# A change to a kernel

A Trainium2 kernel in Tile for eight cores. Each change is traced through the code before it is run; then its result is given, and at the end why.

## The inputs

From the reference program:

~~~python
kernel_name = 'mk_sandwich_d1_jaxref_r8_1c8e9f'
_drawn_inputs = setup_float32
def setup_float32(seed: int=0):
    np.random.seed(seed)
    _w = jnp.asarray
    def _L0_attn_setup():
        import jax, jax.numpy as jnp
        import numpy as np
        import math
        D_MODEL = 256
        N_HEADS = 16
        D_HEAD = 128
        BATCH = 2
        SEQ = 256
        key = jax.random.key(0)
        ks = jax.random.split(key, 5)
        std = 0.02
        x = jax.random.normal(ks[0], (BATCH, SEQ, D_MODEL), dtype=jnp.float32)
        W_Q = std * jax.random.normal(ks[1], (N_HEADS, D_HEAD, D_MODEL), dtype=jnp.float32)
        W_K = std * jax.random.normal(ks[2], (N_HEADS, D_HEAD, D_MODEL), dtype=jnp.float32)
        W_V = std * jax.random.normal(ks[3], (N_HEADS, D_HEAD, D_MODEL), dtype=jnp.float32)
        W_O = std * jax.random.normal(ks[4], (N_HEADS, D_MODEL, D_HEAD), dtype=jnp.float32)
        return {'x': x, 'W_Q': W_Q, 'W_K': W_K, 'W_V': W_V, 'W_O': W_O}
    _L0_attn_in = _L0_attn_setup()
    def _L0_ffn_setup():
        import jax, jax.numpy as jnp
        import numpy as np
        TOP_K = 8
        key = jax.random.key(0)
        k1, k2, k3 = jax.random.split(key, 3)
        B, S, H, E = (4, 512, 256, 64)
        hidden_states = jax.random.normal(k1, (B, S, H), dtype=jnp.float32)
        router_weight = jax.random.normal(k2, (E, H), dtype=jnp.float32)
        router_bias = jnp.zeros((E,), dtype=jnp.float32)
        expert_bias = jax.random.normal(k3, (E, H), dtype=jnp.float32) * 0.1
        return {'hidden_states': hidden_states, 'router_weight': router_weight, 'router_bias': router_bias, 'expert_bias': expert_bias}
    _L0_ffn_in = _L0_ffn_setup()
    _d = {'L0_attn_x': _L0_attn_in['x'], 'L0_attn_W_Q': _L0_attn_in['W_Q'], 'L0_attn_W_K': _L0_attn_in['W_K'], 'L0_attn_W_V': _L0_attn_in['W_V'], 'L0_attn_W_O': _L0_attn_in['W_O'], 'L0_ffn_router_weight': _L0_ffn_in['router_weight'], 'L0_ffn_router_bias': _L0_ffn_in['router_bias'], 'L0_ffn_expert_bias': _L0_ffn_in['expert_bias']}
    _x0 = _d['L0_attn_x']
    _d['L0_attn_x'] = jax.random.normal(jax.random.fold_in(jax.random.key(0), 1), (4, 256, 256), dtype=_x0.dtype)
    del _x0
    return _d
def setup_float32(seed=0):
    import zlib
    import numpy as np
    out = dict(_drawn_inputs(seed))
    spreads = {'L0_ffn_router_bias': (0.0, 0.1)}
    factors = {}
    for name, (base, spread) in spreads.items():
        noise = np.random.default_rng([zlib.crc32(name.encode()), seed]).standard_normal(out[name].shape)
        drawn = base * np.exp(spread * noise) if base else spread * noise
        out[name] = jnp.asarray(drawn.astype(out[name].dtype))
    for name, factor in factors.items():
        out[name] = (out[name] * factor).astype(out[name].dtype)
    return out
def setup_inputs():
    return {k: jnp.asarray(v).astype(jnp.bfloat16) for k, v in setup_float32(0).items()}
~~~

## The kernel

This version passes the check below.

~~~python
import math
import concourse.bass as bass
from concourse import mybir
from concourse.bass import Dst, RemoteDMATransfer
from concourse.kernels.custom_comms.operand import get_peer_info
from concourse.libnrt import ArmIdentity
from concourse.masks import make_identity
FP32 = mybir.dt.float32
BF16 = mybir.dt.bfloat16
ACT = mybir.ActivationFunctionType
ALU = mybir.AluOpType
AX = mybir.AxisListType
EPS = 1e-5
N_ARMS = 128
def input_shard_spec():
    return {
        "L0_attn_x": ("core_a", None, None),
        "L0_attn_W_Q": (("core_b", "hbm"), None, None),
        "L0_attn_W_K": (("core_b", "hbm"), None, None),
        "L0_attn_W_V": (("core_b", "hbm"), None, None),
        "L0_attn_W_O": (("core_b", "hbm"), None, None),
    }
def peers_of(arm):
    base = arm.logical - arm.logical % 8
    by_logical = {}
    for k in range(N_ARMS):
        a = ArmIdentity(k, n=N_ARMS)
        by_logical[a.logical] = a
    return [get_peer_info(arm.pa, by_logical[base + r].pa) for r in range(8)]
def split_mask(masks, per):
    free = 0xFFFF
    out = [0] * len(masks)
    for i in sorted(range(len(masks)), key=lambda i: bin(masks[i]).count("1")):
        got = 0
        for e in range(16):
            if got < per and (free & masks[i]) >> e & 1:
                out[i] |= 1 << e
                free &= ~(1 << e)
                got += 1
        assert got == per
    return out
ORDER = (
    "bn0.D bn1.D ag0.D ag1.D rs0.A ap0.D ap1.D w.34 Tx0.P.01 Tx1.P Ex01.D Ex00.A w.4 qk3.P.2 "
    "bn2.D bn3.D qk1.P.3 Eqk3.A ag2.D ag3.D qk2.P.4 Eqk1.D rs1.A v0.P.5 Eqk2.A ap2.D ka0.P.6 "
    "S1.P.1 ap3.D Ev0.A Tx2.P.02 S2.P.3 M10.D Tx3.P S3.P.4 Ek0.A M20.D v1.P.5 X10.A Ex11.D "
    "M30.D qa0.P.6 X20.A moe.D X30.A Eq0.D mae.D Ev1.A M11.D w.5 S0.P.2 cee.G M21.D X11.A "
    "Ex10.D M00.D X21.A w.5 v3.P.6 R1.D M31.D N11.G X00.A mox.D qk5.P.1 Ev3.A N10.D max.D "
    "M01.D v2.P.5 X31.A cex.G R2.D Eqk5.D qk4.P.3 Ev2.A R3.D qk7.P.0 N20.D X01.A N30.D mow.D "
    "N21.G S5.P.4 Eqk4.A N31.D qk6.P.6 R0.D M50.D Eqk7.A N00.D S4.P.2 M51.D N01.G C3.P.1 "
    "X50.A C2.P.5 M40.D S7.P.3 E3.D Eqk6.A Txo.P.0 M41.D C1.P.4 V3.P.1 X51.A E2.D C0.P.6 E1.D "
    "S6.P.2 Z3.A V2.P.5 E0.D X40.A V1.P.4 R5.D M60.D V0.P.1 N51.D Z1.A Z2.D Z0.A M61.D X41.A "
    "w.4 O0.P.6 Exo.D O1.P X60.A R4.D O2.P M70.D N41.G O3.P N40.D X61.A M71.D g00.D X70.A "
    "R6.D N50.D g01.A N61.D w.6 C4.P.4 X71.A N60.D C5.P.5 sn0.G R70.D E4.D C6.P.1 E5.A N70.D "
    "R71.D w.1 V4.P.2 maw.D E6.A C70.P.0 N71.D cew.G V5.P.3 Z4.D E70.A C71.P.6 V6.P.4 Z5.A "
    "E71.D O4.P.51 Z6.D V70.P.0 O5.P Z70.A V71.P.2 O6.P Z71.A O70.P Twr.P.3 g10.A O71.P Ewr.A "
    "sn10.G g11.A w.2 raw.P.6 sn11.G Eraw.A "
)
def kernel(tc, ins, outs):
    nc = tc.nc
    x, out = ins["L0_attn_x"], outs[0]
    wq, wk, wv, wo = (ins["L0_attn_W_" + n] for n in "QKVO")
    wr, rb, eb = ins["L0_ffn_router_weight"], ins["L0_ffn_router_bias"], ins["L0_ffn_expert_bias"]
    H, T, scale = 4, 4, 1.0 / math.sqrt(128.0)
    E_ = mybir.EngineType
    with (
        tc.sbuf_pool(name="cst", bufs=1) as cst,
        tc.sbuf_pool(name="wrk", bufs=8) as wrk,
        tc.sbuf_pool(name="sml", bufs=8) as sml,
        tc.psum_pool(name="ps", bufs=2) as ps,
        tc.manual_schedule(engines={E_.PE, E_.Activation, E_.DVE, E_.Pool, E_.SP}),
    ):
        xr = cst.tile([128, T, 256], BF16, name="xr")
        xf = x.rearrange("b s d -> (b s) d")
        xl = xf.rearrange("(t p) d -> p t d", p=128)
        qT, kT, vT = (cst.tile([128, 2, 512], BF16, name=n) for n in ("qT", "kT", "vT"))
        oT = cst.tile([128, 1, 1024], BF16, name="oT")
        wr_sb = cst.tile([64, 256], BF16, name="wr_sb")
        eb_sb = cst.tile([64, 256], BF16, name="eb_sb")
        rb_sb = cst.tile([128, 64], BF16, name="rb_sb")
        xo = cst.tile([128, 256], BF16, name="xo")
        nc.sync.dma_start(out=xr[:, 0], in_=xl[:, 0])
        nc.scalar.dma_start(out=xr[:, 1], in_=xl[:, 1])
        nc.scalar.preload_act_table_set("natural_log_exp_and_others")
        nc.sync.dma_start_transpose(out=qT[:], in_=wq.rearrange("h e d -> (h e) d"))
        nc.sync.dma_start_transpose(out=kT[:], in_=wk.rearrange("h e d -> (h e) d"))
        nc.sync.dma_start(out=xr[:, 2:4], in_=xl[:, 2:4])
        nc.sync.dma_start_transpose(out=vT[:], in_=wv.rearrange("h e d -> (h e) d"))
        nc.sync.dma_start_transpose(out=oT[:], in_=wo.rearrange("h d e -> (h d) e"))
        nc.sync.dma_start(out=wr_sb[:], in_=wr[:, :])
        nc.sync.dma_start(out=eb_sb[:], in_=eb[:, :])
        nc.sync.dma_start(out=rb_sb[:], in_=rb[:].unsqueeze(0).to_broadcast([128, 64]))
        pid = nc.sync.partition_id()
        xv = xf.rearrange("(t q r) d -> q t r d", q=4, r=32)
        nc.sync.dma_start(
            out=xo[:], in_=xv[bass.ds(pid % 4, 1)].rearrange("q t r d -> (q t) r d"))
        epst = cst.tile([128, 1], FP32, name="epst")
        nc.vector.memset(epst[:], EPS)
        ident = cst.tile([128, 128], BF16, name="ident")
        make_identity(nc, ident[:])
        mask = cst.tile([128, 256], FP32, name="mask")
        nc.gpsimd.memset(mask[:], 0.0)
        nc.gpsimd.affine_select(
            out=mask[:, 128:256], in_=mask[:, 128:256], compare_op=ALU.is_ge, fill=-1e9,
            base=0, pattern=[[-1, 128]], channel_multiplier=1)
        identf = cst.tile([128, 128], FP32, name="identf")
        nc.gpsimd.tensor_copy(identf[:], ident[:])
        recv = cst.tile([128, 4, 256], BF16, name="recv")
        fin = [cst.tile([128, 4, 256], BF16, name="fin%d" % a) for a in range(2)]
        for a in range(2):
            nc.gpsimd.memset(fin[a][:], 0.0)
        with tc.collective(
            replica_groups=[list(range(8))], shared_outs=[recv[:], fin[0][:], fin[1][:]], sems=4
        ) as cc:
            sem_b = [cc.sems[0], cc.sems[1]]
            sem_f = [cc.sems[2], cc.sems[3]]
            def bank(k, dt=FP32):
                return ps.tile(
                    [128, 512 if dt == FP32 else 1024], dt, name="bank%d" % k, tag="bank%d" % k, bufs=1)
            def copy(eng, dst, src):
                (nc.scalar.copy if eng == "A" else nc.vector.tensor_copy)(dst, src)
            def moments(src, rows, name):
                s6 = sml.tile([rows, 6], FP32, name="s6" + name)
                nc.vector.bn_stats(s6[:], src)
                m2 = cst.tile([rows, 2], FP32, name="m2" + name)
                nc.vector.bn_aggr(m2[:], s6[:])
                return m2
            xn = cst.tile([128, T, 256], BF16, name="xn")
            xT = [cst.tile([128, 2, 256], BF16, name="xT%d" % b) for b in range(2)]
            mv = [cst.tile([128, 2, 2], FP32, name="mv%d" % b) for b in range(2)]
            rstd = [cst.tile([128, 2], FP32, name="rstd%d" % b) for b in range(2)]
            stage = [[cst.tile([128, 256], BF16, name="stage%d%d" % (b, t)) for t in range(2)]
                     for b in range(2)]
            wrc = cst.tile([64, 256], FP32, name="wrc")
            ebc = cst.tile([64, 256], BF16, name="ebc")
            xoc = cst.tile([128, 256], FP32, name="xoc")
            wrT = cst.tile([128, 2, 64], FP32, name="wrT")
            xoT = cst.tile([128, 2, 128], FP32, name="xoT")
            raw_xo = cst.tile([128, 64], FP32, name="raw_xo")
            vxe = cst.tile([128, 1], FP32, name="vxe")
            U = 2 * H
            B = {}
            W = {}
            ops = {}
            def op(name):
                def reg(f):
                    ops[name] = f
                    return f
                return reg
            def evac(dst, src):
                return lambda e: copy(e, dst() if callable(dst) else dst, src())
            def ln(b):
                s6 = {}
                for t in range(2):
                    i = 2 * b + t
                    @op("bn%d" % i)
                    def _(e, i=i):
                        s6[i] = sml.tile([128, 6], FP32, name="st")
                        nc.vector.bn_stats(s6[i][:], xr[:, i])
                    @op("ag%d" % i)
                    def _(e, i=i, t=t):
                        nc.vector.bn_aggr(mv[b][:, t], s6[i][:])
                    @op("ap%d" % i)
                    def _(e, i=i, t=t):
                        nc.vector.tensor_scalar(
                            xn[:, i], xr[:, i], mv[b][:, t, 0:1], rstd[b][:, t:t + 1],
                            op0=ALU.subtract, op1=ALU.mult)
                    @op("Tx%d" % i)
                    def _(e, *banks, i=i, t=t):
                        if t == 0:
                            B["x%d" % b] = [bank(k, BF16) for k in banks]
                        for c in range(2):
                            nc.tensor.transpose(
                                B["x%d" % b][c][:, t * 128:(t + 1) * 128],
                                xn[:, i, c * 128:(c + 1) * 128], ident[:])
                @op("rs%d" % b)
                def _(e):
                    lnv = sml.tile([128, 2], FP32, name="lnv")
                    nc.scalar.activation(lnv[:], mv[b][:, :, 1], ACT.Ln, bias=epst[:])
                    nc.scalar.activation(rstd[b][:], lnv[:], ACT.Exp, scale=-0.5)
                for c in range(2):
                    ops["Ex%d%d" % (b, c)] = evac(xT[b][:, c], lambda c=c: B["x%d" % b][c][:, 0:256])
            def attention(u):
                b, h = divmod(u, H)
                q = wrk.tile([128, 2, 256], BF16, name="qk")
                P = [wrk.tile([128, 128 * (i + 1)], BF16, name="P%d" % i) for i in range(2)]
                N = [wrk.tile([128, 128 * (i + 1)], BF16, name="N%d" % i) for i in range(2)]
                S = [wrk.tile([128, 128 * (i + 1)], FP32, name="S%d" % i) for i in range(2)]
                nm = [sml.tile([128, 1], FP32, name="nm%d" % i) for i in range(2)]
                sm = sml.tile([128, 2], FP32, name="sm")
                rs = sml.tile([128, 2], FP32, name="rs")
                PT = wrk.tile([128, 384], BF16, name="PT")
                z = wrk.tile([128, 256], BF16, name="z")
                def project(p, n):
                    for c in range(2):
                        nc.tensor.matmul(
                            p, (qT, kT)[n][:, c, h * 128:(h + 1) * 128], xT[b][:, c],
                            start=c == 0, stop=c == 1)
                @op("qk%d" % u)
                def _(e, k):
                    p = B["qk%d" % u] = bank(k)
                    for n in range(2):
                        project(p[:, n * 256:(n + 1) * 256], n)
                ops["Eqk%d" % u] = evac(q.rearrange("p n s -> p (n s)"), lambda: B["qk%d" % u][:])
                for n in range(2):
                    @op("%sa%d" % ("qk"[n], u))
                    def _(e, k, n=n):
                        p = B["%s%d" % ("qk"[n], u)] = bank(k)
                        project(p[:, 0:256], n)
                    ops["E%s%d" % ("qk"[n], u)] = evac(
                        q[:, n], lambda n=n: B["%s%d" % ("qk"[n], u)][:, 0:256])
                @op("S%d" % u)
                def _(e, k):
                    p = B["S%d" % u] = bank(k)
                    nc.tensor.matmul(
                        p[:, 0:128], q[:, 0, 0:128], q[:, 1, 0:128], start=True, stop=True)
                    nc.tensor.matmul(p[:, 128:384], q[:, 0, 128:256], q[:, 1], start=True, stop=True)
                def softmax(i, n):
                    @op("M%d%d" % (u, i))
                    def _(e):
                        nc.vector.tensor_tensor_reduce(
                            S[i][:], B["S%d" % u][:, i * 128:i * 128 + n], mask[:, 256 - n:256],
                            -scale, 3e38, op0=ALU.add, op1=ALU.min, accum_out=nm[i][:])
                    @op("X%d%d" % (u, i))
                    def _(e):
                        nc.scalar.activation(
                            P[i][:], S[i][:], ACT.Exp, bias=nm[i][:], scale=-1.0,
                            accum_out=sm[:, i:i + 1])
                    @op("R%d%d" % (u, i))
                    def _(e):
                        nc.vector.reciprocal(rs[:, i:i + 1], sm[:, i:i + 1])
                    @op("N%d%d" % (u, i))
                    def _(e):
                        (nc.gpsimd if e == "G" else nc.vector).tensor_scalar(
                            N[i][:], P[i][:], rs[:, i:i + 1], None, op0=ALU.mult)
                softmax(0, 128)
                softmax(1, 256)
                @op("R%d" % u)
                def _(e):
                    nc.vector.reciprocal(rs[:], sm[:])
                blocks = [N[0][:], N[1][:, 0:128], N[1][:, 128:256]]
                def to_T(key, lo, hi):
                    def f(e, k):
                        p = B[key] = bank(k, BF16)
                        for i in range(lo, hi):
                            nc.tensor.transpose(
                                p[:, (i - lo) * 128:(i - lo + 1) * 128], blocks[i], ident[:])
                    ops["C" + key] = f
                    ops["E" + key] = evac(
                        PT[:, lo * 128:hi * 128], lambda: B[key][:, 0:(hi - lo) * 128])
                to_T("%d" % u, 0, 3)
                to_T("%d0" % u, 0, 1)
                to_T("%d1" % u, 1, 3)
                def v(t):
                    return W["v%d" % (2 * b + t)][:, h * 128:(h + 1) * 128]
                @op("V%d" % u)
                def _(e, k):
                    p = B["V%d" % u] = bank(k)
                    nc.tensor.matmul(p[:, 0:256], v(0), PT[:, 0:256], start=True, stop=False)
                    nc.tensor.matmul(p[:, 128:256], v(1), PT[:, 256:384], start=False, stop=True)
                ops["Z%d" % u] = evac(z[:], lambda: B["V%d" % u][:, 0:256])
                for t in range(2):
                    @op("V%d%d" % (u, t))
                    def _(e, k, t=t):
                        p = B["V%d%d" % (u, t)] = bank(k)[:, 0:128]
                        for j in range(t + 1):
                            nc.tensor.matmul(
                                p, v(j), PT[:, (t + j) * 128:(t + j + 1) * 128],
                                start=j == 0, stop=j == t)
                    ops["Z%d%d" % (u, t)] = evac(
                        z[:, t * 128:(t + 1) * 128], lambda t=t: B["V%d%d" % (u, t)])
                def out_proj(t):
                    nc.tensor.matmul(
                        B["o%d" % b][t], z[:, t * 128:(t + 1) * 128],
                        oT[:, 0, h * 256:(h + 1) * 256],
                        start=h == 0 and (b == 1 or t == 0), stop=h == H - 1,
                        skip_group_check=True)
                @op("O%d" % u)
                def _(e, *banks):
                    if banks:
                        p = [bank(k) for k in banks]
                        B["o%d" % b] = [p[0][:, 0:256], p[1][:, 0:256] if b else p[0][:, 256:512]]
                    for t in range(2):
                        out_proj(t)
                for t in range(2):
                    ops["O%d%d" % (u, t)] = lambda e, t=t: out_proj(t)
            for b in range(2):
                ln(b)
            for u in range(U):
                attention(u)
            for t in range(4):
                W["v%d" % t] = wrk.tile([128, 512], BF16, name="v")
                @op("v%d" % t)
                def _(e, k, t=t):
                    p = B["v%d" % t] = bank(k)
                    for c in range(2):
                        nc.tensor.matmul(
                            p[:], xT[t // 2][:, c, t % 2 * 128:(t % 2 + 1) * 128], vT[:, c],
                            start=c == 0, stop=c == 1)
                ops["Ev%d" % t] = evac(W["v%d" % t][:], lambda t=t: B["v%d" % t][:])
            def send(b, tiles):
                per = 2 if len(tiles) == 2 else 4
                for arm in tc.SwitchCoreId([E_.Pool], n=N_ARMS):
                    pe = peers_of(arm)
                    rank = arm.logical % 8
                    g, hg = rank // 4 * 4, rank % 4
                    masks = split_mask([pe[g + r].peer_dma_mask for r in range(4) for _ in tiles], per)
                    cc.remote_dma_fused([
                        RemoteDMATransfer(
                            dma_engine_mask=masks[r * len(tiles) + j],
                            src=stage[b][t][32 * r:32 * r + 32],
                            dst=Dst(recv[32 * (2 * b + t):32 * (2 * b + t) + 32, hg],
                                    rid=pe[g + r].peer_routing_id,
                                    pnc=pe[g + r].peer_pid, write_sem=sem_b[b].sem))
                        for r in range(4) for j, t in enumerate(tiles)])
            for b in range(2):
                for t in range(2):
                    ops["g%d%d" % (b, t)] = evac(stage[b][t][:], lambda b=b, t=t: B["o%d" % b][t])
            ops["sn0"] = lambda e: send(0, [0, 1])
            ops["sn10"] = lambda e: send(1, [0])
            ops["sn11"] = lambda e: send(1, [1])
            M2 = {}
            def centre(key, dst, src, rows):
                s6 = {}
                @op("mo" + key)
                def _(e):
                    s6[0] = sml.tile([rows, 6], FP32, name="s6" + key)
                    nc.vector.bn_stats(s6[0][:], src[:])
                @op("ma" + key)
                def _(e):
                    M2[key] = cst.tile([rows, 2], FP32, name="m2" + key)
                    nc.vector.bn_aggr(M2[key][:], s6[0][:])
                @op("ce" + key)
                def _(e):
                    nc.gpsimd.tensor_scalar(dst[:], src[:], M2[key][:, 0:1], None, op0=ALU.subtract)
                    if key == "x":
                        nc.gpsimd.tensor_scalar(
                            vxe[:], M2["x"][:, 1:2], 1.0 + EPS, None, op0=ALU.add)
            centre("w", wrc, wr_sb, 64)
            centre("x", xoc, xo, 128)
            centre("e", ebc, eb_sb, 64)
            @op("Twr")
            def _(e, k):
                p = B["wr"] = bank(k)
                for c in range(2):
                    nc.tensor.transpose(
                        p[:, c * 64:(c + 1) * 64], wrc[:, c * 128:(c + 1) * 128], identf[0:64, 0:64])
            ops["Ewr"] = evac(wrT.rearrange("p c e -> p (c e)"), lambda: B["wr"][:, 0:128])
            @op("Txo")
            def _(e, k):
                p = B["xo"] = bank(k, BF16)
                for c in range(2):
                    nc.tensor.transpose(
                        p[:, c * 128:(c + 1) * 128], xo[:, c * 128:(c + 1) * 128], ident[:])
            ops["Exo"] = evac(xoT.rearrange("p c e -> p (c e)"), lambda: B["xo"][:, 0:256])
            @op("raw")
            def _(e, k):
                p = B["raw"] = bank(k)
                for c in range(2):
                    nc.tensor.matmul(
                        p[:, 0:64], xoT[:, c], wrT[:, c], start=c == 0, stop=c == 1)
            ops["Eraw"] = evac(raw_xo[:], lambda: B["raw"][:, 0:64])
            warm = bank(7)[:, 0:128]
            def warm_up(n):
                for _ in range(n):
                    nc.tensor.matmul(warm, ident[:], ident[:], start=True, stop=True)
            for token in ORDER.split():
                name, eng, *banks = token.split(".")
                if name == "w":
                    warm_up(int(eng))
                else:
                    ops[name](eng, *[int(k) for k in "".join(banks)])
            mxo = M2["x"]
            warm_up(14)
            for b in range(2):
                cc.wait_inc(sem_b[b], 16 + 16 * b, acquire=[recv[:]])
            pa = bank(0)[:, 0:256]
            for r in range(4):
                nc.tensor.matmul(pa, ident[:], recv[:, r], start=r == 0, stop=r == 3)
            paT = [bank(1 + c)[:, 0:128] for c in range(2)]
            for c in range(2):
                for r in range(4):
                    nc.tensor.matmul(
                        paT[c], recv[:, r, c * 128:(c + 1) * 128], ident[:],
                        start=r == 0, stop=r == 3)
            def tiny(name):
                return sml.tile([128, 1], FP32, name=name)
            def rsqrt(v, name, bias, scale=1.0):
                l1 = tiny("l" + name)
                nc.scalar.activation(l1[:], v, ACT.Ln, bias=bias, scale=scale)
                r1 = tiny("r" + name)
                nc.scalar.activation(r1[:], l1[:], ACT.Exp, scale=-0.5)
                return r1
            ma = moments(pa, 128, "a")
            paTs = cst.tile([128, 256], FP32, name="paTs")
            for c in range(2):
                nc.scalar.copy(paTs[:, c * 128:(c + 1) * 128], paT[c])
            r = rsqrt(ma[:, 1:2], "a", epst[:])
            junk = cst.tile([128, 256], FP32, name="junk")
            cov2 = tiny("cov2")
            nc.vector.tensor_tensor_reduce(
                junk[:], pa, xoc[:], 2.0 / 256, 0.0, op0=ALU.mult, op1=ALU.add, accum_out=cov2[:])
            A = cst.tile([128, 256], FP32, name="A")
            v1 = tiny("v1")
            nc.vector.scalar_tensor_tensor(
                v1[:], r[:], -EPS, cov2[:], op0=ALU.mult, op1=ALU.add)
            nc.vector.scalar_tensor_tensor(
                A[:], pa, r[:], xo[:], op0=ALU.mult, op1=ALU.add)
            r1 = rsqrt(v1[:], "b", vxe[:], r[:])
            raw = bank(3)
            for c in range(2):
                nc.tensor.matmul(
                    raw[:, 0:64], paTs[:, c * 128:(c + 1) * 128], wrT[:, c],
                    start=c == 0, stop=c == 1)
            warm_up(24)
            L1 = cst.tile([128, 64], FP32, name="L1")
            nc.vector.scalar_tensor_tensor(
                L1[:], raw[:, 0:64], r[:], raw_xo[:], op0=ALU.mult, op1=ALU.add)
            L = cst.tile([128, 64], FP32, name="L")
            nc.vector.scalar_tensor_tensor(
                L[:], L1[:], r1[:], rb_sb[:], op0=ALU.mult, op1=ALU.add)
            nmx = tiny("nmx")
            nc.vector.tensor_reduce(nmx[:], L[:], axis=AX.X, op=ALU.max, negate=True)
            top = cst.tile([128, 8], FP32, name="top")
            nc.vector.max(top[:], L[:])
            e = cst.tile([128, 64], FP32, name="e")
            Z = tiny("Z")
            nc.scalar.activation(e[:], L[:], ACT.Exp, bias=nmx[:], accum_out=Z[:])
            c1 = tiny("c1")
            nc.vector.tensor_scalar(
                c1[:], ma[:, 0:1], r[:], mxo[:, 0:1], op0=ALU.mult, op1=ALU.add)
            Xn = cst.tile([128, 256], BF16, name="Xn")
            nc.scalar.activation(Xn[:], A[:], ACT.Identity, bias=c1[:], scale=-1.0)
            R = cst.tile([128, 64], FP32, name="R")
            nc.vector.match_replace(R[:], top[:], L[:], -3e38)
            em = cst.tile([128, 64], BF16, name="em")
            sw = tiny("sw")
            nc.vector.scalar_tensor_tensor(
                em[:], R[:], -2.9e38, e[:], op0=ALU.is_le, op1=ALU.mult, accum_out=sw[:])
            sn = tiny("sn")
            nc.vector.tensor_scalar(sn[:], sw[:], r1[:], -1.0, op0=ALU.mult, op1=ALU.mult)
            dg = cst.tile([128, 128], BF16, name="dg")
            nc.vector.tensor_scalar(dg[:], ident[:], sn[:], None, op0=ALU.mult)
            pwT = bank(4, BF16)[0:64, 0:128]
            nc.tensor.transpose(pwT, em[:], ident[:])
            emT = cst.tile([64, 128], BF16, name="emT")
            nc.scalar.copy(emT[:], pwT)
            pf = bank(5)[:, 0:256]
            nc.tensor.matmul(pf, dg[:], Xn[:], start=True, stop=False)
            nc.tensor.matmul(pf, emT[:], ebc[:], start=False, stop=True)
            z2 = tiny("z2")
            nc.vector.tensor_scalar(z2[:], Z[:], Z[:], EPS, op0=ALU.mult, op1=ALU.mult)
            mr = tiny("mr")
            nc.vector.tensor_mul(mr[:], ma[:, 0:1], r[:])
            B = cst.tile([128, 256], FP32, name="B")
            nc.vector.tensor_scalar(B[:], A[:], mr[:], None, op0=ALU.subtract)
            ss = tiny("ss")
            sq = cst.tile([128, 256], FP32, name="sq")
            nc.scalar.activation(sq[:], pf, ACT.Square, accum_out=ss[:])
            rf = rsqrt(ss[:], "f", z2[:], 1.0 / 256)
            y = cst.tile([128, 256], BF16, name="y")
            nc.vector.scalar_tensor_tensor(
                y[:], pf, rf[:], B[:], op0=ALU.mult, op1=ALU.add)
            for arm in tc.SwitchCoreId([E_.Pool], n=N_ARMS):
                pe = peers_of(arm)
                rank = arm.logical % 8
                a, hg = rank // 4, rank % 4
                per = 4 if a == 0 else 2
                masks = split_mask([pe[0].peer_dma_mask] * 4, per)
                cc.remote_dma_fused([
                    RemoteDMATransfer(
                        dma_engine_mask=masks[t],
                        src=y[32 * t:32 * t + 32],
                        dst=Dst(fin[a][32 * hg:32 * hg + 32, t],
                                rid=pe[0].peer_routing_id, pnc=pe[0].peer_pid,
                                write_sem=sem_f[a].sem))
                    for t in range(4)])
                if rank == 0:
                    cc.wait_inc(sem_f[0], 4 * 16, acquire=[fin[0][:]])
                    cc.wait_inc(sem_f[1], 4 * 8, acquire=[fin[1][:]])
            ov = out.rearrange("b s d -> (b s) d").rearrange("(a n p) d -> a p n d", a=2, p=128)
            nc.sync.dma_start(out=ov[0], in_=fin[0][:])
            nc.sync.dma_start(out=ov[1], in_=fin[1][:])
~~~

## The check

Each version is built for the chip and then run in the instruction-level simulator with its race detector on. The run must end, and the outputs must be finite and agree with the reference within bounds. A version can fail by a data race, a semaphore race, a deadlock, NaN or inf, wrong values, a read of memory that it has not written, or a refusal by the build. The simulator fills memory that was never written with NaN and refuses most reads of bytes that still belong to an earlier tile. Tile gives a tile its slot at its first write; tiles of one tag take their slots in the order in which the code first writes them, while other ready work may be reordered; a deadlock over slots is found when the kernel is built.

## Change 1, to the kernel above

~~~diff
--- before.py
+++ after.py
@@ -40,20 +40,20 @@
         assert got == per
     return out
 ORDER = (
-    "bn0.D bn1.D ag0.D ag1.D rs0.A ap0.D ap1.D w.34 Tx0.P.01 Tx1.P Ex01.D Ex00.A w.4 qk3.P.2 "
-    "bn2.D bn3.D qk1.P.3 Eqk3.A ag2.D ag3.D qk2.P.4 Eqk1.D rs1.A v0.P.5 Eqk2.A ap2.D ka0.P.6 "
-    "S1.P.1 ap3.D Ev0.A Tx2.P.02 S2.P.3 M10.D Tx3.P S3.P.4 Ek0.A M20.D v1.P.5 X10.A Ex11.D "
-    "M30.D qa0.P.6 X20.A moe.D X30.A Eq0.D mae.D Ev1.A M11.D w.5 S0.P.2 cee.G M21.D X11.A "
-    "Ex10.D M00.D X21.A w.5 v3.P.6 R1.D M31.D N11.G X00.A mox.D qk5.P.1 Ev3.A N10.D max.D "
-    "M01.D v2.P.5 X31.A cex.G R2.D Eqk5.D qk4.P.3 Ev2.A R3.D qk7.P.0 N20.D X01.A N30.D mow.D "
-    "N21.G S5.P.4 Eqk4.A N31.D qk6.P.6 R0.D M50.D Eqk7.A N00.D S4.P.2 M51.D N01.G C3.P.1 "
-    "X50.A C2.P.5 M40.D S7.P.3 E3.D Eqk6.A Txo.P.0 M41.D C1.P.4 V3.P.1 X51.A E2.D C0.P.6 E1.D "
-    "S6.P.2 Z3.A V2.P.5 E0.D X40.A V1.P.4 R5.D M60.D V0.P.1 N51.D Z1.A Z2.D Z0.A M61.D X41.A "
-    "w.4 O0.P.6 Exo.D O1.P X60.A R4.D O2.P M70.D N41.G O3.P N40.D X61.A M71.D g00.D X70.A "
-    "R6.D N50.D g01.A N61.D w.6 C4.P.4 X71.A N60.D C5.P.5 sn0.G R70.D E4.D C6.P.1 E5.A N70.D "
-    "R71.D w.1 V4.P.2 maw.D E6.A C70.P.0 N71.D cew.G V5.P.3 Z4.D E70.A C71.P.6 V6.P.4 Z5.A "
-    "E71.D O4.P.51 Z6.D V70.P.0 O5.P Z70.A V71.P.2 O6.P Z71.A O70.P Twr.P.3 g10.A O71.P Ewr.A "
-    "sn10.G g11.A w.2 raw.P.6 sn11.G Eraw.A "
+    "bn0.D ag0.D bn1.D ag1.D rs0.A ap0.D ap1.D w.34 Tx0.P.01 Tx1.P Ex01.D Ex00.A bn3.D w.4 "
+    "qa0.P.2 ka0.P.3 bn2.D Eq0.A qk3.P.4 ag3.D Ek0.A ag2.D qk1.P.5 rs1.A Eqk3.D S0.P.6 v0.P.1 "
+    "Eqk1.A ap3.G M00.D ap2.D S3.P.0 X00.A qk2.P.2 M01.D Ev0.A M30.D S1.P.3 Tx2.P.45 v1.P.6 "
+    "M31.D X30.A Tx3.P mow.D X01.A Ex10.D maw.D X31.A Ex11.D cee.G R0.D M10.D w.6 qk6.P.1 "
+    "Ev1.A N00.D R3.D M11.D qk4.P.0 Eqk2.A N30.D N01.G N31.D Eqk6.A v2.P.4 mox.D Eqk4.D cew.G "
+    "X10.A S2.P.5 C0.P.6 Ev2.A S6.P.3 max.D M20.D C3.P.2 E0.D v3.P.1 X11.A cex.G M60.D E3.D "
+    "qk7.P.0 X60.A M61.D X20.A R1.D V3.P.4 M21.D qk5.P.6 Ev3.A Eqk7.D N11.G S4.P.2 X21.A "
+    "Twr.P.3 Z3.D N10.G Eqk5.A M40.D Txo.P.5 R2.D S7.P.1 Ewr.D X40.A N20.G C1.P.0 N21.D "
+    "V0.P.4 M41.D Exo.A S5.P.6 Z0.A C2.P.3 E1.D raw.P.5 X41.A M50.D E2.D V1.P.2 M51.D X50.A "
+    "V2.P.4 R4.D O0.P.0 X61.A Z1.D N40.G Z2.D X51.A w.2 O1.P N41.G Eraw.D R6.D O2.P M70.D "
+    "O3.P R5.D N60.D X70.A N61.G N50.D w.1 C4.P.3 N51.D g00.A R70.D M71.D w.1 C5.P.6 E4.A "
+    "N70.D w.1 C6.P.2 g01.A E5.D V4.P.4 X71.A E6.D C70.P.5 sn0.G V5.P.1 E70.D Z4.A V6.P.3 "
+    "R71.D V70.P.0 Z5.A N71.D w.1 O4.P.62 Z6.A Z70.D C71.P.5 O5.P E71.D O6.P O70.P V71.P.4 "
+    "g10.D Z71.A w.3 O71.P sn10.G g11.A sn11.G "
 )
 def kernel(tc, ins, outs):
     nc = tc.nc
@@ -74,8 +74,7 @@
         xl = xf.rearrange("(t p) d -> p t d", p=128)
         qT, kT, vT = (cst.tile([128, 2, 512], BF16, name=n) for n in ("qT", "kT", "vT"))
         oT = cst.tile([128, 1, 1024], BF16, name="oT")
-        wr_sb = cst.tile([64, 256], BF16, name="wr_sb")
-        eb_sb = cst.tile([64, 256], BF16, name="eb_sb")
+        ew = cst.tile([128, 256], BF16, name="ew")
         rb_sb = cst.tile([128, 64], BF16, name="rb_sb")
         xo = cst.tile([128, 256], BF16, name="xo")
         nc.sync.dma_start(out=xr[:, 0], in_=xl[:, 0])
@@ -86,8 +85,8 @@
         nc.sync.dma_start(out=xr[:, 2:4], in_=xl[:, 2:4])
         nc.sync.dma_start_transpose(out=vT[:], in_=wv.rearrange("h e d -> (h e) d"))
         nc.sync.dma_start_transpose(out=oT[:], in_=wo.rearrange("h d e -> (h d) e"))
-        nc.sync.dma_start(out=wr_sb[:], in_=wr[:, :])
-        nc.sync.dma_start(out=eb_sb[:], in_=eb[:, :])
+        nc.sync.dma_start(out=ew[0:64], in_=eb[:, :])
+        nc.sync.dma_start(out=ew[64:128], in_=wr[:, :])
         nc.sync.dma_start(out=rb_sb[:], in_=rb[:].unsqueeze(0).to_broadcast([128, 64]))
         pid = nc.sync.partition_id()
         xv = xf.rearrange("(t q r) d -> q t r d", q=4, r=32)
@@ -130,7 +129,7 @@
             rstd = [cst.tile([128, 2], FP32, name="rstd%d" % b) for b in range(2)]
             stage = [[cst.tile([128, 256], BF16, name="stage%d%d" % (b, t)) for t in range(2)]
                      for b in range(2)]
-            wrc = cst.tile([64, 256], FP32, name="wrc")
+            ewc = cst.tile([128, 256], FP32, name="ewc")
             ebc = cst.tile([64, 256], BF16, name="ebc")
             xoc = cst.tile([128, 256], FP32, name="xoc")
             wrT = cst.tile([128, 2, 64], FP32, name="wrT")
@@ -161,7 +160,7 @@
                         nc.vector.bn_aggr(mv[b][:, t], s6[i][:])
                     @op("ap%d" % i)
                     def _(e, i=i, t=t):
-                        nc.vector.tensor_scalar(
+                        (nc.gpsimd if e == "G" else nc.vector).tensor_scalar(
                             xn[:, i], xr[:, i], mv[b][:, t, 0:1], rstd[b][:, t:t + 1],
                             op0=ALU.subtract, op1=ALU.mult)
                     @op("Tx%d" % i)
@@ -230,8 +229,12 @@
                         nc.vector.reciprocal(rs[:, i:i + 1], sm[:, i:i + 1])
                     @op("N%d%d" % (u, i))
                     def _(e):
-                        (nc.gpsimd if e == "G" else nc.vector).tensor_scalar(
-                            N[i][:], P[i][:], rs[:, i:i + 1], None, op0=ALU.mult)
+                        if e == "G":
+                            nc.gpsimd.tensor_tensor(
+                                N[i][:], P[i][:], rs[:, i:i + 1].to_broadcast([128, n]), op=ALU.mult)
+                        else:
+                            nc.vector.tensor_scalar(
+                                N[i][:], P[i][:], rs[:, i:i + 1], None, op0=ALU.mult)
                 softmax(0, 128)
                 softmax(1, 256)
                 @op("R%d" % u)
@@ -335,16 +338,19 @@
                     if key == "x":
                         nc.gpsimd.tensor_scalar(
                             vxe[:], M2["x"][:, 1:2], 1.0 + EPS, None, op0=ALU.add)
-            centre("w", wrc, wr_sb, 64)
+            centre("w", ewc, ew, 128)
             centre("x", xoc, xo, 128)
-            centre("e", ebc, eb_sb, 64)
+            @op("cee")
+            def _(e):
+                nc.gpsimd.tensor_copy(ebc[:], ewc[0:64])
             @op("Twr")
             def _(e, k):
                 p = B["wr"] = bank(k)
                 for c in range(2):
                     nc.tensor.transpose(
-                        p[:, c * 64:(c + 1) * 64], wrc[:, c * 128:(c + 1) * 128], identf[0:64, 0:64])
-            ops["Ewr"] = evac(wrT.rearrange("p c e -> p (c e)"), lambda: B["wr"][:, 0:128])
+                        p[:, c * 128:(c + 1) * 128], ewc[:, c * 128:(c + 1) * 128], identf[:])
+            ops["Ewr"] = evac(
+                wrT[:], lambda: B["wr"][:, 0:256].rearrange("p (c e) -> p c e", c=2)[:, :, 64:128])
             @op("Txo")
             def _(e, k):
                 p = B["xo"] = bank(k, BF16)
~~~

### Trace

1. Hunks in the diff's order.
   - ORDER is replaced: new issue order, new bank numbers, engine letters such as `ap3.G`, `N10.G`, `N40.G`. The tokens `moe` and `mae` are gone, and `Eq0`, `Ek0` are kept through `qa0`/`ka0`.
   - `wr_sb`, `eb_sb` [64,256] BF16 become one `ew` [128,256] BF16.
   - Two DMAs now write `ew[0:64]` from `eb` and `ew[64:128]` from `wr`.
   - `wrc` [64,256] FP32 becomes `ewc` [128,256] FP32.
   - `ap` may run on gpsimd.
   - `N` on Pool becomes `tensor_tensor` with a broadcast `rs` column.
   - `centre("w", ewc, ew, 128)` replaces two centrings. `cee` becomes a copy from `ewc[0:64]` to `ebc`.
   - `Twr` transposes 128 rows, and `Ewr` picks columns 64 to 127 of each half.

2. Are the names in ORDER all registered? `moe`/`mae` are no longer registered and no longer issued. `mow`, `maw`, `cew`, `mox`, `max`, `cex` come from the two `centre` calls, and `cee` from its own `@op`. `Twr`, `Ewr`, `Txo`, `Exo`, `raw`, `Eraw` exist. No lookup fails here.

3. Bank reuse, tags `bank0`..`bank7` with `bufs=1`. Would a bank be rewritten in program order before its readers are issued?
   - First trips: `Tx0.P.01` takes 0 and 1, and `Ex01`, `Ex00` follow. `qa0` takes 2, `ka0` 3, `qk3` 4, `qk1` 5, `S0` 6. `v0` takes 1 after the Ex copies, `S3` takes 0, and `qk2` takes 2 after `Eq0`. `S1` takes 3 after `Ek0`. `Tx2.P.45` follows `Eqk3` and `Eqk1`; `v1` takes 6 after `M00`, `M01`.
   - Middle: `qk6.P.1` follows `Ev0`; `qk4.P.0` follows `M30`, `M31`; `v2.P.4` and `S2.P.5` follow `Ex10`, `Ex11`; `C0.P.6` follows `Ev1`; `S6.P.3` follows `M10`, `M11`; `C3.P.2` follows `Eqk2`. `qk7.P.0` follows `Eqk4`, `qk5.P.6` follows `E0`, `Twr.P.3` follows `M60`, `M61`, and `Txo.P.5` follows `M20`, `M21`.
   - Last: `O0.P.0` follows `E1`; `C70.P.5` follows `Eraw`; `V70.P.0` follows `g00`, `g01`; `O4.P.62` follows `E5` and `E6`; `C71.P.5` follows `E70`; `V71.P.4` follows `Z4`.
   Every reader precedes the next holder, so no slot cycle appears.

4. Attention producers and consumers. `S0` comes after `Eq0`, `Ek0`; `S3` after `Eqk3`; `C0` after `N00.D`, `N01.G`; `C1` after `N10.G`, `N11.G`; `C2` after `N20.G`, `N21.D`. `R1` comes after `X10`, `X11`, and `R4` after `X40`, `X41`. `V3` needs `v2`, `v3`'s neighbours: u=3 is b=0, so v0 and v1, evacuated by `Ev0`, `Ev1`. `V4` needs v2 and v3, evacuated by `Ev2`, `Ev3`. These closures hold by printed order.

5. LN order: `bn3.D` before `bn2.D`, `ag3` before `ag2`, both before `rs1.A`. `ap3.G` and `ap2.D` follow `rs1`, and `Tx2`, `Tx3` come after both. The pool operands `xn`, `xr`, `mv`, `rstd` are all in SBUF, so the PSUM ban on GpSimd that the Trainium skill's PSUM page states is not touched.

6. Pool `tensor_tensor`: `N[i]` BF16, `P[i]` BF16, and `rs[:, i:i+1].to_broadcast([128, n])` FP32 with step 0 along the free axis. All are SBUF operands with the same partitions. The mixed widths concern a multiply, not the integer path, and the shapes agree at [128,128] or [128,256]. Nothing printed makes this illegal.

7. Packed loads: `ew[0:64]` and `ew[64:128]` together cover all 128 rows, so `mow` (`bn_stats` over `src[:]`) and `maw` with rows=128 read written bytes.

8. `Twr`: p[:, c*128:(c+1)*128] receives ewc-block transposed, with `identf[:]` [128,128]. The sum is 256 FP32 columns, within the 512 of a bank. Columns 64..127 of each half are the router rows, and `Ewr` gives [128,2,64], matching `wrT[:]`. Is `ewc` written by then? `cew.G` precedes `Twr.P.3`, so this reader is served.

9. `cee`: `nc.gpsimd.tensor_copy(ebc[:], ewc[0:64])`. Who writes `ewc`? Only `nc.gpsimd.tensor_scalar(dst[:], src[:], M2[key][:, 0:1], ...)` in op `cew`, with `dst` = `ewc`. No memset of `ewc` is printed. Where do the tokens sit?
   - New ORDER row 4: `M31.D X30.A Tx3.P mow.D X01.A Ex10.D maw.D X31.A Ex11.D cee.G R0.D`.
   - New ORDER row 5 end: `mox.D Eqk4.D cew.G`.
   The loop `for token in ORDER.split()` calls the ops in that order, so `cee` is called about 20 tokens before `cew`.

10. Could anything swap them? Both are on Pool, and `tc.manual_schedule(engines={... E_.Pool ...})` keeps the listed order. Dependencies are recorded from accesses as they are traced: at `cee` no write of `ewc` has been seen, so no read-after-write edge can exist. The later `cew` only gains a write-after-read edge, which fixes the wrong order further. In the old code `cee` read `eb_sb`, which a DMA had written, and so its place before `cew` was harmless; now it depends on `cew`.

11. Consequence. At `cee` the tile `ewc` has had no first write, and so holds no slot and no data. The read is of memory never written, either caught as such or delivering the NaN fill into `ebc`, and from there through `nc.tensor.matmul(pf, emT[:], ebc[:], ...)` to `y`. The read at `cee` comes first.

12. Remaining places. The tail reads `wrT`, `raw_xo`, `xoc`, `M2["x"]`, all written: `cex` after `max`, `raw` after `Ewr`, `Exo`, and `Eraw` before the tail. Sends: `sn0` after `g00`, `g01`; `sn10` after `g10`; `sn11` after `g11`. Semaphore amounts and waits are unchanged.

13. Weighing. The single fault found is the early `cee`, certain on every schedule because the call order itself puts the read of `ewc` ahead of its only writer. A builder refusal of a tile with no slot, or NaN later on, would be other faces of the same read; the expected report is a read of unwritten memory.

Verdict before the run: it reads memory that it has not written, or goes out of bounds (chance of passing: 3 in 100).

### Result

The version read memory that it had not written, or went out of bounds.

~~~text
concourse.bass_interp.WorkerFailure: Worker process crashed during simulation: 1 (exit code 1), 2 (exit code 1), 3 (exit code 1), 4 (exit code 1), 5 (exit code 1), 6 (exit code 1), 7 (exit code 1), 8 (exit code 1)
Worker 1 raised RuntimeError: Attempt to read data for sbuf tensor ewc_163 (id: 32) accessed memory that's uninitialized
(The other workers' errors are in this exception's `raised`, and on stderr.)
~~~

## Trying a fix

Step 9 of the trace found this fault, and steps 10 and 11 follow it through: the message's `ewc_163`, uninitialized on workers 1 to 8, is the tile that `cee.G` reads before `cew.G`, its only writer. A repair has to issue `cee` after `cew`.

~~~diff
--- before.py
+++ after.py
@@ -44,6 +44,6 @@
     "qa0.P.2 ka0.P.3 bn2.D Eq0.A qk3.P.4 ag3.D Ek0.A ag2.D qk1.P.5 rs1.A Eqk3.D S0.P.6 v0.P.1 "
     "Eqk1.A ap3.G M00.D ap2.D S3.P.0 X00.A qk2.P.2 M01.D Ev0.A M30.D S1.P.3 Tx2.P.45 v1.P.6 "
-    "M31.D X30.A Tx3.P mow.D X01.A Ex10.D maw.D X31.A Ex11.D cee.G R0.D M10.D w.6 qk6.P.1 "
-    "Ev1.A N00.D R3.D M11.D qk4.P.0 Eqk2.A N30.D N01.G N31.D Eqk6.A v2.P.4 mox.D Eqk4.D cew.G "
+    "M31.D X30.A Tx3.P mow.D X01.A Ex10.D maw.D X31.A Ex11.D R0.D M10.D w.6 qk6.P.1 "
+    "Ev1.A N00.D R3.D M11.D qk4.P.0 Eqk2.A N30.D N01.G N31.D Eqk6.A v2.P.4 mox.D Eqk4.D cew.G cee.G "
     "X10.A S2.P.5 C0.P.6 Ev2.A S6.P.3 max.D M20.D C3.P.2 E0.D v3.P.1 X11.A cex.G M60.D E3.D "
     "qk7.P.0 X60.A M61.D X20.A R1.D V3.P.4 M21.D qk5.P.6 Ev3.A Eqk7.D N11.G S4.P.2 X21.A "
~~~

With `cee.G` directly behind `cew.G`, the copy reads written rows 0 to 63 of `ewc`, and Tile records the dependency. `ebc` is needed only by the last `pf` matmul, so nothing waits for it earlier. No tile, bank or semaphore count changes. What remains is a fault the first one hid, such as the Pool `tensor_tensor` with a broadcast scalar column or another misplaced token; the bank and producer orders hold on recounting, so a pass is likely. Chance of passing: 91 in 100.

The patched version passed the check.

The run confirms that moving `cee.G` 18 places, to just behind `cew.G`, cures the fault; the patched version was not run on a chip. The packed load, the new order and the Pool broadcast multiply all stay, and no other place needs mending. One reading is off: "uninitialized on workers 1 to 8". The line that names the tensor is worker 1's; for the others only exit code 1 is printed.

## Why change 1 failed

The rule comes from the code: the loop over `ORDER` calls the ops in listed order, and a read traced before its tile's first write depends on no write. In the first kernel `cee` centred `eb_sb`, filled by its own DMA, with moments from `moe` and `mae`, so its place relative to `cew` did not matter.

A chip would be harmed too (not run): `ebc` would hold values copied from leftover bytes and enter `pf` through the matmul with `emT`.

The trace in hindsight. Step 9 decided it, with step 10: `cew` is the sole writer of `ewc` and is called after `cee`.

Step 3's walk over the banks holds against the printed list. Step 4 is right that `V3`, with u=3 and b=0, uses v0 and v1; only its phrase about the neighbours of `v2` and `v3` is loosely worded.

Step 10's reading of `manual_schedule` rests partly on builder behaviour not printed; the failing run and the patched version's pass both agree with it. The failing run shows only that the build takes the Pool broadcast multiply of step 6, since it stopped at `cee`, ahead of the first such multiply on Pool; the patched version keeps it and passes.

To carry over. When an op in a hand-ordered schedule is changed to read another op's result, check that its token comes after the producer's token in the order list.
